# A change to a kernel

A Trainium2 kernel in raw Bass. Each change is traced through the code before it is run; then its result is given, and at the end why.

## The inputs

The reference program's inputs, by name, type and shape:

~~~text
L0_attn_hidden_states: float32 [4, 512, 512]
L0_attn_w_q_down: float32 [512, 192]
L0_attn_w_q_up_nope: float32 [192, 4096]
L0_attn_w_q_up_rope: float32 [192, 2048]
L0_attn_w_kv_down: float32 [512, 64]
L0_attn_w_k_rope: float32 [512, 64]
L0_attn_w_uk: float32 [4096, 64]
L0_attn_w_uv: float32 [4096, 64]
L0_attn_w_out: float32 [4096, 512]
L0_ffn_W_base: float32 [512, 512]
L0_ffn_b_base: float32 [512]
L0_ffn_lora_A: float32 [16, 8, 512]
L0_ffn_lora_B: float32 [16, 512, 8]
L0_ffn_router_W: float32 [16, 512]
L0_ffn_router_b: float32 [16]
L0_ffn_domain_prior: float32 [16]
L0_ffn_active: int32 [4]
~~~

## The kernel

This version passes the check below. Parts that the changes do not touch are left out, as marked.

~~~python
from contextlib import ExitStack
import numpy as np
import concourse.bass as bass
from concourse import mybir
F32 = mybir.dt.float32
F32R = mybir.dt.float32r
BF16 = mybir.dt.bfloat16
I32 = mybir.dt.int32
ALU = mybir.AluOpType
ACT = mybir.ActivationFunctionType
AX = mybir.AxisListType.X
P = 128
NB, S, D = 4, 512, 512
ST = S // P
KC = D // P
H = 32
QL, KVL, DN, DR, DV = 192, 64, 128, 64, 128
HD = KVL + DR
HALF = DR // 2
NE, R = 4, 8
NZ = NE * R
EPS_LN = 1e-5
EPS_PRIOR = 1e-12
LORA_SCALE = 16.0 / 8.0
SCORE_SCALE = float(np.float32(1.0) / np.sqrt(np.float32(DN + DR)))
MASKED = -1e30
PAIRS = H // 2
OH = D // 2
W0 = OH + NZ + NE
WB = W0 + OH
DC = QL + KVL + DR
UNITS = 5
BODY_PAIRS = 4
BODY = UNITS * BODY_PAIRS
BODIES = PAIRS // BODY_PAIRS
MEMBERS = (
    ((0, 3, 0),),
    ((1, 3, 0),),
    ((0, 2, 0), (0, 0, 384)),
    ((1, 2, 0), (1, 0, 384)),
    ((0, 1, 0), (1, 1, 256)),
)
RING = 4
T_LAG = 3
PV_SLOT = {0: 0, 2: 1, 3: 2}
PV_GROUP = (0, 0, 1, 1, 2)
ACT_BANKS = (0, 2, 4)
ACT_COPIES = (1, 1, 2, 2, 3)
DVE_COPIES = (0, 1, 1, 2, 2)
_INS = ["L0_attn_hidden_states", "L0_attn_w_q_down", "L0_attn_w_q_up_nope", "L0_attn_w_q_up_rope",
        "L0_attn_w_kv_down", "L0_attn_w_k_rope", "L0_attn_w_uk", "L0_attn_w_uv", "L0_attn_w_out",
        "L0_ffn_W_base", "L0_ffn_b_base", "L0_ffn_lora_A", "L0_ffn_lora_B", "L0_ffn_router_W",
        "L0_ffn_router_b", "L0_ffn_domain_prior", "L0_ffn_active"]
def rope_tables():
    f = np.float32
    freqs = f(1.0) / f(10000.0) ** (np.arange(0, DR, 2, dtype=f) / f(DR))
    wavelengths = f(2.0 * np.pi) / freqs
    ramp = np.clip((wavelengths / f(4096.0) - f(1.0)) / f(32.0 - 1.0), f(0.0), f(1.0))
    inv_freq = freqs / (f(1.0) - ramp + ramp * f(40.0))
    angle = np.arange(S, dtype=f)[:, None] * inv_freq[None, :]
    cos = np.cos(angle).astype(f).reshape(ST, P, HALF).transpose(1, 0, 2)
    sin = np.sin(angle).astype(f).reshape(ST, P, HALF).transpose(1, 0, 2)
    return np.ascontiguousarray(cos), np.ascontiguousarray(np.stack([sin, -sin], axis=2))
def build(nc, hidden, w_q_down, w_q_up_nope, w_q_up_rope, w_kv_down, w_k_rope, w_uk, w_uv, w_out,
          W_base, b_base, lora_A, lora_B, router_W, router_b, domain_prior, active,
          rope_cos, rope_sin, out):
    with ExitStack() as ctx:
        def sem(name):
            return ctx.enter_context(nc.semaphore(name))
# ... lines 70 to 72 left out
        def place(name, shape, dt, at=None):
# ... lines 74 to 78 left out
            assert where[0] <= sbuf_end, (name, where[0] - sbuf_end)
            return t
        wb_hi = place("wb_hi", [P, KC, WB], F32R)
        wb_lo = place("wb_lo", [P, KC, WB], F32R)
# ... lines 83 to 100 left out
        def columns(at, n):
            return small[:, at:at + n]
        prior_row = columns(9, 4)
        logit, neg_logit_max, logit_exp, logit_sum = columns(13, 4), columns(17, 1), columns(18, 4), columns(22, 1)
# ... lines 105 to 152 left out
        oT_hi = [place(f"oT_hi{i}", [P, S], F32R, rb) for i in range(2)]
        oT_lo = [place(f"oT_lo{i}", [P, S], F32R, rb) for i in range(2)]
        Y = [ctx.enter_context(nc.psum_tensor(f"Y{i}", [P, 2, 512], F32)) for i in range(2)]
        X = [ctx.enter_context(nc.psum_tensor(f"X{i}", [P, 512], F32)) for i in range(2)]
        Z = [ctx.enter_context(nc.psum_tensor(f"Z{i}", [P, 512], F32)) for i in range(2)]
        score_ps, probT_ps = X, Z
        o_ps, out_ps, q_ps, qT_ps = Y[0][:, 0, :], Y[0][:, 1, :], Y[1][:, 0, :], Y[1][:, 1, :]
        def f32(t):
            return t.bitcast(F32)
# ... lines 162 to 176 left out
        GATHERED = 5 * NE + 1
        def loop(eng, start, end):
            return nc.Fori(start, end, engines=(eng.engine,), hint_back_edge=True)
# ... lines 180 to 183 left out
        def first(i):
            return isinstance(i, int) and i == 0
        with nc.Block() as block:
# ... lines 187 to 229 left out
            @block.gpsimd
            def _(pool):
                pool.memset(ident[:], 0.0).then_inc(ident_set, 1)
                pool.memset(causal[:], 0.0).then_inc(ident_set, 1)
                pool.memset(ones, 1.0)
                pool.memset(minus_half, -0.5)
                pool.memset(up_nat[:], 0.0).then_inc(up_zeroed, 1)
                pool.wait_ge(ident_set, 2)
                pool.affine_select(out=ident[:], in_=ident[:], compare_op=ALU.not_equal, fill=1.0, base=0,
                                   pattern=[[-1, P]], channel_multiplier=1).then_inc(ident_set, 1)
                pool.affine_select(out=causal[:], in_=causal[:], compare_op=ALU.is_ge, fill=MASKED, base=0,
                                   pattern=[[-1, P]], channel_multiplier=1).then_inc(masks_set, 1)
                pool.wait_ge(ident_set, 3)
                pool.tensor_copy(ident_bf[:], ident[:]).then_inc(masks_set, 1)
            @block.scalar
            def _(act):
# ... lines 246 to 257 left out
                for c in range(KC):
                    act.wait_ge(ffnT_ps, c + 1)
                    nc.scalar.activation(wb_hi[:, c, 0:OH], Y[c % 2][:, 0, 0:OH], ACT.Copy)
                    nc.scalar.activation(wb_hi[:, c, W0:WB], Y[c % 2][:, 0, OH:D], ACT.Copy)
                    nc.scalar.activation(wb_hi[:, c, OH:W0], Y[c % 2][:, 1, 0:NZ + NE], ACT.Copy).then_inc(ffn_hi, 1)
                act.wait_ge(upT_ps, 1)
                nc.scalar.activation(lora_up[:], Z[0][:], ACT.Copy).then_inc(up_hi, 1)
                act.wait_ge(down_in, 48)
                nc.scalar.activation(wd_hi[:], down_nat[:], ACT.Copy).then_inc(down_hi_set, 1)
                act.wait_ge(qside_in, 64)
                nc.scalar.activation(wq1_hi[:, :, KVL:HD], rope_a[:], ACT.Copy)
                nc.scalar.activation(wq2[:, :, KVL:HD], rope_bb[:], ACT.Copy).then_inc(rope_hi_set, 1)
                def query_hi(g):
                    act.wait_ge(nopeT_ps, g + 1)
                    nc.scalar.activation(nopeT_a[:], X[0][:].rearrange("p (h q) -> p h q", h=4),
                                         ACT.Copy).then_inc(nopeTa_set, 1)
                    act.wait_ge(fold_ps, g + 1)
                    nc.scalar.activation(wq1_hi[:, bass.ds(4 * g, 4), 0:KVL],
                                         Z[1][:, 0:256].rearrange("p (h r) -> p h r", h=4), ACT.Copy)
                    nc.scalar.activation(wq2[:, bass.ds(4 * g, 4), 0:KVL],
                                         Z[1][:, 256:512].rearrange("p (h r) -> p h r", h=4),
                                         ACT.Copy).then_inc(fold_hi, 1)
                rounds(act, G4, query_hi)
                act.wait_ge(fold_lo, G4)
                def output_hi(i):
                    for j in range(2):
                        act.wait_ge(outw_ps, 2 * i + j + 1)
                        nc.scalar.activation(wo_hi[:, bass.ds(4 * i + 2 * j, 2), :], Y[j][:],
                                             ACT.Copy).then_inc(outw_hi, 1)
                rounds(act, G4 // 2, output_hi)
                act.wait_ge(prior_eps, 1)
# ... lines 289 to 347 left out
            def _(dve):
# ... lines 349 to 356 left out
                for c in range(KC):
                    dve.wait_ge(ffn_hi, c + 1)
                    nc.vector.tensor_tensor(wb_lo[:, c, 0:OH], Y[c % 2][:, 0, 0:OH], f32(wb_hi[:, c, 0:OH]), ALU.subtract)
                    nc.vector.tensor_tensor(wb_lo[:, c, W0:WB], Y[c % 2][:, 0, OH:D], f32(wb_hi[:, c, W0:WB]),
                                            ALU.subtract)
                    nc.vector.tensor_tensor(wb_lo[:, c, OH:W0], Y[c % 2][:, 1, 0:NZ + NE], f32(wb_hi[:, c, OH:W0]),
                                            ALU.subtract).then_inc(ffn_lo, 1)
                dve.wait_ge(up_hi, 1)
                nc.vector.tensor_tensor(lora_up[64:P, :], Z[0][64:P, :], f32(lora_up[64:P, :]),
                                        ALU.subtract).then_inc(up_lo, 1)
                dve.wait_ge(down_hi_set, 1)
                nc.vector.tensor_tensor(wd_lo[:], down_nat[:], f32(wd_hi[:]), ALU.subtract)
                dve.wait_ge(rope_hi_set, 1)
                nc.vector.tensor_tensor(wq1_lo[:, :, KVL:HD], rope_a[:], f32(wq1_hi[:, :, KVL:HD]), ALU.subtract)
                nc.vector.tensor_tensor(wq2[64:P, :, KVL:HD], rope_bb[64:P, :, :], f32(wq2[64:P, :, KVL:HD]), ALU.subtract)
                def query_lo(g):
                    dve.wait_ge(nopeT_ps, g + 1)
# ... lines 374 to 377 left out
                    nc.vector.tensor_tensor(wq1_lo[:, heads, 0:KVL],
                                            Z[1][:, 0:256].rearrange("p (h r) -> p h r", h=4),
                                            f32(wq1_hi[:, heads, 0:KVL]), ALU.subtract)
                    nc.vector.tensor_tensor(wq2[64:P, heads, 0:KVL],
                                            Z[1][64:P, 256:512].rearrange("p (h r) -> p h r", h=4),
                                            f32(wq2[64:P, heads, 0:KVL]), ALU.subtract).then_inc(fold_lo, 1)
                rounds(dve, G4, query_lo)
                def output_lo(i):
                    for j in range(2):
                        dve.wait_ge(outw_hi, 2 * i + j + 1)
                        pairs = bass.ds(4 * i + 2 * j, 2)
                        nc.vector.tensor_tensor(wo_lo[:, pairs, :], Y[j][:], f32(wo_hi[:, pairs, :]),
                                                ALU.subtract).then_inc(outw_lo, 1)
                rounds(dve, G4 // 2, output_lo)
                dve.wait_ge(prior_ln, 1)
# ... lines 393 to 406 left out
        probT_by_act, probT_by_dve = sem("probT_by_act"), sem("probT_by_dve")
        pv_done = sem("pv_done")
        oT_hi_set, oT_lo_set = sem("oT_hi_set"), sem("oT_lo_set")
        q_done, q_lat_set, q_rot_set, q_tok_set = sem("q_done"), sem("q_lat_set"), sem("q_rot_set"), sem("q_tok_set")
        qT_done, qT_hi_set, qT_lo_set = sem("qT_done"), sem("qT_hi_set"), sem("qT_lo_set")
        y_ps, y_added = sem("y_ps"), sem("y_added")
        def attention(b, slot_work, tail):
            for u in range(BODY):
                slot_work(0, u)
            with loop(b[1], 1, BODIES - 1) as g:
                for u in range(BODY):
                    slot_work(g, u)
            for u in range(BODY + tail):
                slot_work(BODIES - 1, u)
        def known(g, u, least):
            return not isinstance(g, int) or BODY * g + u >= least
        def within(g, u, most):
            return not isinstance(g, int) or BODY * g + u <= most
        def output_reads(b, g, p):
            if p % 2 == 1:
                return 32 * b + 4 * output_index(g, p) + ST
            return 32 * b + 4 * output_index(g, p - 1) + ST
        def output_index(g, p):
            return (BODY_PAIRS // 2) * g + (p - 3) // 2
        def copy_probT(eng, do, b, g, v):
            pair = 16 * b + BODY_PAIRS * g + v // UNITS
            eng.wait_ge(probT_done, 80 * b + BODY * g + v + 1)
            if known(g, v, RING):
                w = v - RING
                eng.wait_ge(pv_done, 3 * (16 * b + BODY_PAIRS * g + w // UNITS) + PV_GROUP[w % UNITS] + 1)
            if eng.engine == nc.scalar.engine:
                do.activation(probT[v % RING][:], probT_ps[v % 2][:], ACT.Copy).then_inc(probT_by_act, 1)
            else:
                do.tensor_copy(probT[v % RING][:], probT_ps[v % 2][:]).then_inc(probT_by_dve, 1)
        SLOTS = UNITS * PAIRS
        LAST_PAIR = PAIRS - 1
        with nc.Block() as block:
            @block.sync
            def _(sp):
                def sequence(b, last):
                    for t in range(ST):
                        sp.wait_ge(x_updated, 8 * b + 4 + t + 1)
                        sp.dma_start(out[bass.ds(b, 1), t * P:(t + 1) * P, :].rearrange("a p d -> (a p) d"),
                                     x_sb[:, t, :]).then_inc(x_out[t], 16)
                    for t in range(ST):
                        sp.wait_ge(x_out[t], 16 * (b + 1))
                        if not last:
                            sp.dma_start(x_sb[:, t, :], hidden[bass.ds(b + 1, 1), t * P:(t + 1) * P, :]
                                         .rearrange("a p d -> (a p) d")).then_inc(x_in[t], 16)
                with loop(sp, 0, NB - 1) as b:
                    sequence(b, False)
                sequence(NB - 1, True)
            @block.gpsimd
            def _(pool):
                def z_constants(after=None):
                    if after is not None:
                        pool.wait_ge(y_added, after)
                    for i in range(2):
                        pad = ident[:, 0:2 * (63 - NZ)].rearrange("p (a z) -> p a z", a=2)
                        nc.gpsimd.tensor_tensor(za[i][:, :, NZ + 1:64], pad, pad, ALU.subtract)
                        nc.gpsimd.tensor_tensor(za[i][:, :, NZ], ones, ones, ALU.mult)
                        last = nc.gpsimd.tensor_tensor(zT_lo[i][:], ident[:], ident[:], ALU.subtract)
                    last.then_inc(z_static, 1)
                def rough_deviations(two):
                    pool.wait_ge(var_set, two + 1)
                    nc.gpsimd.tensor_tensor(rough[:], var_eps[:], minus_half, ALU.pow).then_inc(rough_set, 1)
                z_constants()
                with loop(pool, 0, NB) as b:
                    for two in range(4):
                        rough_deviations(6 * b + two)
                    def halves(n, half):
                        m = 32 * b + 2 * n + half
                        pool.wait_ge(q_rot_set, m + 1)
                        rot = q_tok[:, :, :, KVL:HD].rearrange("p t h (k f) -> p (t h) k f", k=2)
                        nc.gpsimd.tensor_tensor(rot, rot, q_sin[:, :, ::-1, :], ALU.add).then_inc(q_tok_set, 1)
                    halves(0, 0)
                    halves(0, 1)
                    def work(g, u):
                        if known(g, u, 1) and within(g, u, SLOTS):
                            v = u - 1
                            n = 80 * b + BODY * g + v
                            pool.wait_ge(inv_sum_set, n + 1)
                            for m, (_, i, c) in enumerate(MEMBERS[v % UNITS]):
                                w = (i + 1) * P
                                last = nc.gpsimd.tensor_tensor(prob[v % RING][:, c:c + w], prob[v % RING][:, c:c + w],
                                                               inv_sum[:, v % RING, m:m + 1].broadcast_to([P, w]),
                                                               ALU.mult)
                            last.then_inc(prob_scaled, 1)
                        if u % UNITS in (0, 2) and within(g, u, UNITS * LAST_PAIR - 1):
                            halves(BODY_PAIRS * g + u // UNITS + 1, (u % UNITS) // 2)
                    attention((b, pool), work, 1)
                    z_constants(32 * (b + 1))
                    for two in range(4, 6):
                        rough_deviations(6 * b + two)
            @block.tensor
            def _(pe):
                def transpose_x(m, t):
                    pe.wait_ge(xn_set, m + 1)
                    for c in range(KC):
                        last = nc.tensor.transpose(X[t % 2][:, c * P:(c + 1) * P],
                                                   xn[t % 2][:, c * P:(c + 1) * P], ident[:])
                    last.then_inc(xT_ps, 1)
                def ffn(b, which):
                    def main(t):
                        m, f = 12 * b + 8 * which + t, 8 * b + 4 * which + t
                        pe.wait_ge(xT_hi_set, m + 1)
                        pe.wait_ge(xT_lo_set, m + 1)
                        if t >= 2:
                            pe.wait_ge(x_updated, f - 1)
                        for c in range(KC):
                            for j, (xt, w) in enumerate(((xT_hi, wb_hi), (xT_hi, wb_lo), (xT_lo, wb_hi))):
                                for half, (a, z) in enumerate(((0, W0), (W0, WB))):
                                    last = nc.tensor.matmul(Y[t % 2][:, half, 0:z - a], xt[t % 2][:, c, :], w[:, c, a:z],
                                                            start=(c == 0 and j == 0), stop=(c == KC - 1 and j == 2))
                        last.then_inc(ffn_ps, 1)
                    def lora(t):
                        f = 8 * b + 4 * which + t
                        pe.wait_ge(za_set, f + 1)
                        nc.tensor.transpose(Z[t % 2][:, 0:P], za[t % 2][:].rearrange("p a z -> p (a z)"),
                                            ident[:]).then_inc(zT_ps, 1)
                        pe.wait_ge(zT_hi_set, f + 1)
                        pe.wait_ge(zT_lo_set, f + 1)
                        for j, zt in enumerate((zT_hi, zT_lo)):
                            for half in range(2):
                                last = nc.tensor.matmul(Y[t % 2][:, half, 0:OH], zt[t % 2][:],
                                                        lora_up[:, half * OH:(half + 1) * OH],
                                                        start=False, stop=(j == 1), skip_group_check=True)
                        last.then_inc(y_done, 1)
                    transpose_x(12 * b + 8 * which, 0)
                    for t in range(ST):
                        if t + 1 < ST:
                            transpose_x(12 * b + 8 * which + t + 1, t + 1)
                        main(t)
                        if t:
                            lora(t - 1)
                    lora(ST - 1)
                def down_projection(b):
                    def main(t):
                        m = 12 * b + 4 + t
                        pe.wait_ge(xT_hi_set, m + 1)
                        pe.wait_ge(xT_lo_set, m + 1)
                        if t >= 2:
                            pe.wait_ge(down_set, 4 * b + t - 1)
                            pe.wait_ge(k_cos_set, 4 * b + t - 1)
                        else:
                            pe.wait_ge(x_updated, 8 * b + t + 3)
                        for c in range(KC):
                            for j, (xt, w) in enumerate(((xT_hi, wd_hi), (xT_hi, wd_lo), (xT_lo, wd_hi))):
                                last = nc.tensor.matmul(Y[t % 2][:, 0, 0:DC], xt[t % 2][:, c, :], w[:, c, :],
                                                        start=(c == 0 and j == 0), stop=(c == KC - 1 and j == 2))
                        last.then_inc(down_ps, 1)
                    def transposes(t):
                        pe.wait_ge(down_set, 4 * b + t + 1)
                        pe.wait_ge(k_rot_set, 4 * b + t + 1)
                        if t >= 2:
                            pe.wait_ge(ckT_hi, 4 * b + t - 1)
                            pe.wait_ge(ckT_lo, 4 * b + t - 1)
                        for a in range(3):
                            last = nc.tensor.transpose(Z[t % 2][:, a * P:(a + 1) * P], down[t % 2][:, a, :], ident[:])
                        last.then_inc(ckT_ps, 1)
                    transpose_x(12 * b + 4, 0)
                    for t in range(ST):
                        if t + 1 < ST:
                            transpose_x(12 * b + 4 + t + 1, t + 1)
                        main(t)
                        if t:
                            transposes(t - 1)
                    transposes(ST - 1)
                def q_products(b, n, half, opening):
                    m = 32 * b + 2 * n + half
                    if not opening:
                        pe.wait_ge(q_lat_set, m)
                        pe.wait_ge(q_rot_set, m)
                    cols = [w[:, bass.ds(2 * n, 2), :].rearrange("p h r -> p (h r)") for w in (wq1_hi, wq1_lo, wq2)]
                    for tt in range(2):
                        rows = slice((2 * half + tt) * P, (2 * half + tt + 1) * P)
                        parts = ((cq_hi[:, 0, rows], cols[0]), (cq_hi[:, 0, rows], cols[1]), (cq_lo[:, 0, rows], cols[0]),
                                 (cq_hi[:, 1, rows], cols[2]), (cq_lo[:, 1, rows], cols[2]))
                        for j, (c, w) in enumerate(parts):
                            last = nc.tensor.matmul(q_ps[:, tt * 256:(tt + 1) * 256], c, w, start=(j == 0), stop=(j == 4))
                    last.then_inc(q_done, 1)
                def q_transposes(b, n, half, opening):
                    m = 32 * b + 2 * n + half
                    pe.wait_ge(q_tok_set, m + 1)
                    pe.wait_ge(q_lat_set, m + 1)
                    if not opening:
                        pe.wait_ge(qT_hi_set, m)
                        pe.wait_ge(qT_lo_set, m)
                    for h in range(2):
                        for tt in range(2):
                            last = nc.tensor.transpose(qT_ps[:, (2 * h + tt) * P:(2 * h + tt + 1) * P],
                                                       q_tok[:, tt, h, :], ident[:])
                    last.then_inc(qT_done, 1)
                def scores(b, g, u):
                    n = 80 * b + BODY * g + u
                    pair = 16 * b + BODY_PAIRS * g + u // UNITS
                    if u % UNITS == 0:
                        pe.wait_ge(qT_hi_set, 2 * pair + 2)
                        pe.wait_ge(qT_lo_set, 2 * pair + 2)
                    if known(g, u, 2):
                        pe.wait_ge(prob_set, n - 1)
# ... lines 608 to 617 left out
                def bank_copies(b, g, v):
                    pair = 16 * b + BODY_PAIRS * g + v // UNITS
                    return 3 * pair + ACT_COPIES[v % UNITS], 2 * pair + DVE_COPIES[v % UNITS]
                def transpose_probs(b, g, v):
                    pe.wait_ge(prob_scaled, 80 * b + BODY * g + v + 1)
                    if known(g, v, 2):
                        by_act, by_dve = bank_copies(b, g, v - 2)
                        if (v - 2) % UNITS in ACT_BANKS:
# ... lines 626 to 633 left out
                def pv(b, g, p, group):
                    pair = 16 * b + BODY_PAIRS * g + p
                    banks = [k for k in range(UNITS) if PV_GROUP[k] == group]
                    by_act, by_dve = bank_copies(b, g, UNITS * p + banks[-1])
                    pe.wait_ge(probT_by_act, by_act)
                    pe.wait_ge(probT_by_dve, by_dve)
                    if group == 0 and known(g, UNITS * p, UNITS):
                        pe.wait_ge(oT_hi_set, pair)
                        pe.wait_ge(oT_lo_set, pair)
                    where = {}
                    for k in banks:
                        for h, i, c in MEMBERS[k]:
                            where[i, h] = (probT[(UNITS * p + k) % RING], c)
                    for i in sorted({i for i, _ in where}, reverse=True):
                        for j in range(i + 1):
                            for h in range(2):
                                src, c = where[i, h]
                                last = nc.tensor.matmul(o_ps[64 * h:64 * h + 64, i * P:(i + 1) * P], ckv[:, j, :],
                                                        src[:, c + j * P:c + (j + 1) * P], start=(j == 0), stop=(j == i),
                                                        tile_position=(0, 64 * h))
                    last.then_inc(pv_done, 1)
                def output(b, g, two, t):
                    n = 32 * b + 4 * two + t
                    if t == 0:
                        pe.wait_ge(oT_hi_set, 16 * b + 2 * two + 2)
                        pe.wait_ge(oT_lo_set, 16 * b + 2 * two + 2)
                    if not (isinstance(two, int) and two == 0 and t == 0):
                        pe.wait_ge(y_added, n)
                    rows = slice(t * P, (t + 1) * P)
                    for k in range(2):
                        w_hi, w_lo = (w[:, bass.ds(2 * two + k, 1), :].rearrange("p a o -> p (a o)")
                                      for w in (wo_hi, wo_lo))
                        for j, (o, w) in enumerate(((oT_hi, w_hi), (oT_hi, w_lo), (oT_lo, w_hi))):
                            last = nc.tensor.matmul(out_ps, o[k][:, rows], w, start=(k == 0 and j == 0),
                                                    stop=(k == 1 and j == 2))
                    last.then_inc(y_ps, 1)
                with loop(pe, 0, NB) as b:
                    ffn(b, 0)
                    down_projection(b)
                    pe.wait_ge(ckT_hi, 4 * (b + 1))
                    pe.wait_ge(ckT_lo, 4 * (b + 1))
                    q_products(b, 0, 0, True)
                    q_transposes(b, 0, 0, True)
                    q_products(b, 0, 1, False)
                    q_transposes(b, 0, 1, False)
                    def work(g, u):
                        k, p = u % UNITS, u // UNITS
                        if within(g, u, SLOTS - 1):
                            scores(b, g, u)
                        if known(g, u, T_LAG) and within(g, u, SLOTS - 1 + T_LAG):
                            transpose_probs(b, g, u - T_LAG)
                        queries = within(g, u, UNITS * LAST_PAIR - 1)
                        n = BODY_PAIRS * g + p + 1
                        if k in (0, 2) and queries:
                            q_products(b, n, k // 2, False)
                        if k in PV_SLOT and known(g, u, UNITS):
                            pv(b, g, p - 1, PV_SLOT[k])
                        if p % 2 == 1 and k < ST and known(g, u, 3 * UNITS):
                            output(b, g, output_index(g, p), k)
                        if k in (1, 3) and queries:
                            q_transposes(b, n, k // 2, False)
                    attention((b, pe), work, UNITS)
                    for t in range(ST):
                        output(b, BODIES - 1, PAIRS // 2 - 1, t)
                    ffn(b, 1)
            @block.scalar
            def _(act):
                def xT_high(m, t):
                    act.wait_ge(xT_ps, m + 1)
                    nc.scalar.activation(xT_hi[t % 2][:].rearrange("p c q -> p (c q)"), X[t % 2][:],
                                         ACT.Copy).then_inc(xT_hi_set, 1)
                def ffn(b, which):
                    m0, f0 = 12 * b + 8 * which, 8 * b + 4 * which
                    xT_high(m0, 0)
                    xT_high(m0 + 1, 1)
                    for t in range(ST):
                        act.wait_ge(max_set, f0 + t + 1)
                        nc.scalar.activation(logit_exp, logit, ACT.Exp, bias=neg_logit_max, scale=1.0,
                                             accum_out=logit_sum).then_inc(logit_exp_set, 1)
                        if t + 2 < ST:
                            xT_high(m0 + t + 2, t + 2)
                        act.wait_ge(zT_ps, f0 + t + 1)
                        nc.scalar.activation(zT_hi[t % 2][:], Z[t % 2][:, 0:P], ACT.Copy).then_inc(zT_hi_set, 1)
                def down_projection(b):
                    m0 = 12 * b + 4
                    xT_high(m0, 0)
                    xT_high(m0 + 1, 1)
                    for t in range(ST):
                        act.wait_ge(k_cos_set, 4 * b + t + 1)
                        if t >= 2:
                            act.wait_ge(ckT_ps, 4 * b + t - 1)
                        flat = down[t % 2][:].rearrange("p a r -> p (a r)")
                        nc.scalar.activation(flat[:, 0:QL], Y[t % 2][:, 0, 0:QL], ACT.Copy)
                        nc.scalar.activation(flat[:, QL:2 * P + KVL], Y[t % 2][:, 0, P:QL + KVL], ACT.Copy)
                        nc.scalar.activation(ckv[:, t, :], Y[t % 2][:, 0, QL:QL + KVL], ACT.Copy).then_inc(down_set, 1)
                        if t + 2 < ST:
                            xT_high(m0 + t + 2, t + 2)
                        rows = slice(t * P, (t + 1) * P)
                        act.wait_ge(ckT_ps, 4 * b + t + 1)
                        nc.scalar.activation(cq_hi[:, :, rows], Z[t % 2][:, 0:2 * P].rearrange("p (a q) -> p a q", a=2),
                                             ACT.Copy)
                        nc.scalar.activation(kT_hi[:, rows], Z[t % 2][:, 2 * P:3 * P], ACT.Copy,
                                             scale=SCORE_SCALE).then_inc(ckT_hi, 1)
                def q_latent(b, n, half):
                    m = 32 * b + 2 * n + half
                    act.wait_ge(q_rot_set, m + 1)
                    if not (isinstance(n, int) and n == 0 and half == 0):
                        act.wait_ge(qT_done, m)
                    nc.scalar.activation(q_tok[:, :, :, 0:KVL].rearrange("p t h r -> p (t h) r"),
                                         q_ps.rearrange("p (a r) -> p a r", r=HD)[:, :, 0:KVL],
                                         ACT.Copy).then_inc(q_lat_set, 1)
                def qT_high(b, n, half, par):
                    act.wait_ge(qT_done, 32 * b + 2 * n + half + 1)
                    nc.scalar.activation(qT_hi[par][:, :, half * 256:(half + 1) * 256],
                                         qT_ps.rearrange("p (h q) -> p h q", h=2), ACT.Copy).then_inc(qT_hi_set, 1)
                with loop(act, 0, NB) as b:
                    ffn(b, 0)
                    down_projection(b)
                    for half in range(2):
                        q_latent(b, 0, half)
                        qT_high(b, 0, half, 0)
                    def work(g, u):
                        k, p = u % UNITS, u // UNITS
                        pair = 16 * b + BODY_PAIRS * g + p
                        if within(g, u, SLOTS - 1):
                            n = 80 * b + BODY * g + u
                            act.wait_ge(neg_max_set, n + 1)
                            if known(g, u, RING):
                                act.wait_ge(probT_done, n - RING + 1)
                            for m, (_, i, c) in enumerate(MEMBERS[k]):
                                w = (i + 1) * P
                                last = nc.scalar.activation(prob[u % RING][:, c:c + w], score_ps[u % 2][:, c:c + w],
                                                            ACT.Exp, bias=neg_max[:, u % RING, m:m + 1], scale=1.0,
                                                            accum_out=row_sum[:, u % RING, m:m + 1])
                            last.then_inc(prob_set, 1)
                        v = u - T_LAG
                        if known(g, u, T_LAG) and within(g, u, SLOTS - 1 + T_LAG) and v % UNITS in ACT_BANKS:
                            copy_probT(act, nc.scalar, b, g, v)
                        if within(g, u, UNITS * LAST_PAIR - 1):
                            n1 = BODY_PAIRS * g + p + 1
                            if k in (1, 3):
                                q_latent(b, n1, k // 2)
                            if k in (2, 4):
                                qT_high(b, n1, k // 2 - 1, (p + 1) % 2)
                        if k == 3 and known(g, u, UNITS):
                            act.wait_ge(pv_done, 3 * pair)
                            if known(g, u, 3 * UNITS):
                                act.wait_ge(y_ps, output_reads(b, g, p))
                            nc.scalar.activation(oT_hi[(p - 1) % 2][:], o_ps, ACT.Copy).then_inc(oT_hi_set, 1)
                    attention((b, act), work, UNITS)
                    ffn(b, 1)
            @block.vector
            def _(dve):
                def deviations(m, two, t, loaded=None):
                    for k in range(2):
                        if loaded is not None:
                            dve.wait_ge(x_in[t + k], loaded)
                        nc.vector.bn_stats(stats[:, k, :], x_sb[:, t + k, :]).then_inc(stats_set, 1)
                    mean_e, dev_e, mean_o, dev_o = stats[:, :, 1], stats[:, :, 2], stats[:, :, 4], stats[:, :, 5]
                    dve.wait_ge(stats_set, m + 2)
                    nc.vector.tensor_tensor(mean[:], mean_e, mean_o, ALU.add)
                    nc.vector.tensor_tensor(gap[:], mean_e, mean_o, ALU.subtract)
                    nc.vector.tensor_tensor(devs[:], dev_e, dev_o, ALU.add).then_inc(aggr_set, 1)
                    dve.wait_ge(aggr_set, 3 * two + 1)
                    nc.vector.tensor_scalar(mean[:], mean[:], 0.5, None, ALU.mult)
                    nc.vector.tensor_scalar(devs[:], devs[:], 1.0 / D, EPS_LN, ALU.mult, ALU.add)
                    nc.vector.tensor_tensor(gap[:], gap[:], gap[:], ALU.mult).then_inc(aggr_set, 1)
                    dve.wait_ge(aggr_set, 3 * two + 2)
# ... lines 802 to 813 left out
                def norm(m, t):
                    if t >= 2:
                        dve.wait_ge(xT_ps, m - 1)
                    nc.vector.tensor_scalar(xn[t % 2][:], x_sb[:, t, :], mean[:, t % 2:t % 2 + 1], rstd[:, t % 2:t % 2 + 1],
                                            ALU.subtract, ALU.mult).then_inc(xn_set, 1)
                def xT_low(m, t):
                    dve.wait_ge(xT_hi_set, m + 1)
                    nc.vector.tensor_tensor(xT_lo[t % 2][:].rearrange("p c q -> p (c q)"), X[t % 2][:],
                                            f32(xT_hi[t % 2][:]).rearrange("p c q -> p (c q)"),
                                            ALU.subtract).then_inc(xT_lo_set, 1)
                def ffn(b, which):
                    m0, f0 = 12 * b + 8 * which, 8 * b + 4 * which
                    loaded = None if which else 16 * (b + 1)
                    deviations(m0, 6 * b + 4 * which, 0, loaded)
                    norm(m0, 0)
                    norm(m0 + 1, 1)
                    xT_low(m0, 0)
                    xT_low(m0 + 1, 1)
                    dve.wait_ge(z_static, b + 1 + which)
                    for t in range(ST):
                        f = f0 + t
                        dve.wait_ge(ffn_ps, f + 1)
                        nc.vector.tensor_tensor(logit, Y[t % 2][:, 0, OH + NZ:W0], prior_row,
                                                ALU.add).then_inc(logit_set, 1)
                        dve.wait_ge(logit_set, f + 1)
                        nc.vector.reduce_max(neg_logit_max, logit, AX, negate=True).then_inc(max_set, 1)
                        if t == 0:
                            deviations(m0 + 2, 6 * b + 4 * which + 1, 2, loaded)
                        if t + 2 < ST:
                            norm(m0 + t + 2, t + 2)
                        dve.wait_ge(logit_exp_set, f + 1)
                        nc.vector.reciprocal(inv_logit_sum, logit_sum).then_inc(sum_inv_set, 1)
                        dve.wait_ge(sum_inv_set, f + 1)
                        nc.vector.tensor_scalar(alpha, logit_exp, inv_logit_sum, LORA_SCALE,
                                                ALU.mult, ALU.mult).then_inc(alpha_set, 1)
                        dve.wait_ge(alpha_set, f + 1)
                        if t >= 2:
                            dve.wait_ge(zT_ps, f - 1)
                        gate = alpha.unsqueeze(2).broadcast_to([P, NE, R])
                        for half in range(2):
                            last = nc.vector.tensor_tensor(za[t % 2][:, half, 0:NZ].rearrange("p (e r) -> p e r", e=NE),
                                                           Y[t % 2][:, 0, OH:OH + NZ].rearrange("p (e r) -> p e r", e=NE),
                                                           gate, ALU.mult)
                        last.then_inc(za_set, 1)
                        if t + 2 < ST:
                            xT_low(m0 + t + 2, t + 2)
                        dve.wait_ge(zT_hi_set, f + 1)
                        nc.vector.tensor_tensor(zT_lo[t % 2][0:64, :], Z[t % 2][0:64, 0:P], f32(zT_hi[t % 2][0:64, :]),
                                                ALU.subtract).then_inc(zT_lo_set, 1)
                        dve.wait_ge(y_done, f + 1)
                        row = x_sb[:, t, :].rearrange("p (a o) -> p a o", a=2)
                        nc.vector.scalar_tensor_tensor(out=row, in0=Y[t % 2][:, :, 0:OH], scalar=0.5, in1=row,
                                                       op0=ALU.mult, op1=ALU.add).then_inc(x_updated, 1)
                def down_projection(b):
                    m0 = 12 * b + 4
                    dve.wait_ge(x_updated, 8 * b + 2)
                    deviations(m0, 6 * b + 2, 0)
                    norm(m0, 0)
                    norm(m0 + 1, 1)
                    xT_low(m0, 0)
                    xT_low(m0 + 1, 1)
                    for t in range(ST):
                        d = 4 * b + t
                        dve.wait_ge(down_ps, d + 1)
                        if t >= 2:
                            dve.wait_ge(ckT_ps, d - 1)
                        key = Y[t % 2][:, 0, QL + KVL:DC].rearrange("p (k f) -> p k f", k=2)
                        rot = down[t % 2][:, 2, KVL:HD].rearrange("p (k f) -> p k f", k=2)
                        nc.vector.tensor_tensor(rot, key, cos_sb[:, t, :].unsqueeze(1).broadcast_to([P, 2, HALF]), ALU.mult)
                        nc.vector.tensor_tensor(k_sin[:], key, sin_sb[:, t, :, :], ALU.mult).then_inc(k_cos_set, 1)
                        dve.wait_ge(k_cos_set, d + 1)
                        nc.vector.tensor_tensor(rot, rot, k_sin[:, ::-1, :], ALU.add).then_inc(k_rot_set, 1)
                        if t == 0:
                            dve.wait_ge(x_updated, 8 * b + 4)
                            deviations(m0 + 2, 6 * b + 3, 2)
                        if t + 2 < ST:
                            norm(m0 + t + 2, t + 2)
                            xT_low(m0 + t + 2, t + 2)
                        rows = slice(t * P, (t + 1) * P)
                        dve.wait_ge(ckT_hi, d + 1)
                        nc.vector.tensor_tensor(cq_lo[:, 0, rows], Z[t % 2][:, 0:P], f32(cq_hi[:, 0, rows]), ALU.subtract)
                        nc.vector.tensor_tensor(cq_lo[0:64, 1, rows], Z[t % 2][0:64, P:2 * P], f32(cq_hi[0:64, 1, rows]),
                                                ALU.subtract)
                        nc.vector.scalar_tensor_tensor(out=kT_lo[:, rows], in0=Z[t % 2][:, 2 * P:3 * P], scalar=SCORE_SCALE,
                                                       in1=f32(kT_hi[:, rows]), op0=ALU.mult,
                                                       op1=ALU.subtract).then_inc(ckT_lo, 1)
                def q_rotary(b, n, half):
                    m = 32 * b + 2 * n + half
                    dve.wait_ge(q_done, m + 1)
                    if not (isinstance(n, int) and n == 0 and half == 0):
                        dve.wait_ge(qT_done, m)
                    for tt in range(2):
                        t = 2 * half + tt
                        q = q_ps[:, tt * 256:(tt + 1) * 256].rearrange("p (h r) -> p h r", h=2)[:, :, KVL:HD] \
                            .rearrange("p h (k f) -> p h k f", k=2)
                        nc.vector.tensor_tensor(q_tok[:, tt, :, KVL:HD].rearrange("p h (k f) -> p h k f", k=2), q,
                                                cos_sb[:, t, :].unsqueeze(1).unsqueeze(1).broadcast_to([P, 2, 2, HALF]),
                                                ALU.mult)
                        last = nc.vector.tensor_tensor(q_sin[:, 2 * tt:2 * tt + 2, :, :], q,
                                                       sin_sb[:, t, :, :].unsqueeze(1).broadcast_to([P, 2, 2, HALF]),
                                                       ALU.mult)
                    last.then_inc(q_rot_set, 1)
                def qT_low(b, n, half, par):
                    dve.wait_ge(qT_hi_set, 32 * b + 2 * n + half + 1)
                    at = slice(half * 256, (half + 1) * 256)
                    nc.vector.tensor_tensor(qT_lo[par][:, :, at], qT_ps.rearrange("p (h q) -> p h q", h=2),
                                            f32(qT_hi[par][:, :, at]), ALU.subtract).then_inc(qT_lo_set, 1)
                def inverse_sums(b, g, v):
                    n = 80 * b + BODY * g + v
                    dve.wait_ge(prob_set, n + 1)
                    k = len(MEMBERS[v % UNITS])
                    nc.vector.reciprocal(inv_sum[:, v % RING, 0:k], row_sum[:, v % RING, 0:k]).then_inc(inv_sum_set, 1)
                def add_output(b, two, t):
                    dve.wait_ge(y_ps, 32 * b + 4 * two + t + 1)
                    nc.vector.tensor_tensor(x_sb[:, t, :], out_ps, x_sb[:, t, :], ALU.add).then_inc(y_added, 1)
                with loop(dve, 0, NB) as b:
                    ffn(b, 0)
                    down_projection(b)
                    for half in range(2):
                        q_rotary(b, 0, half)
                        qT_low(b, 0, half, 0)
                    def work(g, u):
                        k, p = u % UNITS, u // UNITS
                        pair = 16 * b + BODY_PAIRS * g + p
                        if within(g, u, SLOTS - 1):
                            dve.wait_ge(scores_ps, 80 * b + BODY * g + u + 1)
                            for m, (_, i, c) in enumerate(MEMBERS[k]):
                                last = nc.vector.reduce_max(neg_max[:, u % RING, m:m + 1],
                                                            score_ps[u % 2][:, c:c + (i + 1) * P], AX, negate=True)
                            last.then_inc(neg_max_set, 1)
                        if known(g, u, 1) and within(g, u, SLOTS):
                            inverse_sums(b, g, u - 1)
                        v = u - T_LAG
                        if known(g, u, T_LAG) and within(g, u, SLOTS - 1 + T_LAG) and v % UNITS not in ACT_BANKS:
                            copy_probT(dve, nc.vector, b, g, v)
                        if within(g, u, UNITS * LAST_PAIR - 1):
                            n1 = BODY_PAIRS * g + p + 1
                            if k in (2, 4):
                                qT_low(b, n1, k // 2 - 1, (p + 1) % 2)
                            if k in (0, 2):
                                q_rotary(b, n1, k // 2)
                        if k == 3 and known(g, u, UNITS):
                            dve.wait_ge(oT_hi_set, pair)
                            nc.vector.tensor_tensor(oT_lo[(p - 1) % 2][:], o_ps, f32(oT_hi[(p - 1) % 2][:]),
                                                    ALU.subtract).then_inc(oT_lo_set, 1)
                        if p % 2 == 1 and k < ST and known(g, u, 3 * UNITS):
                            add_output(b, output_index(g, p), k)
                    attention((b, dve), work, UNITS)
                    for t in range(ST):
                        add_output(b, PAIRS // 2 - 1, t)
                    ffn(b, 1)
def kernel(**inputs):
    import numpy as _np
    import concourse.bacc as _bacc
    from concourse import mybir as _mybir
    from concourse.bass_utils import run_bass_kernel_spmd as _run
    nc = _bacc.Bacc("TRN2", target_bir_lowering=False, num_devices=1)
    arrays, args = {}, []
    for name in _INS:
        a = _np.ascontiguousarray(inputs[name])
        arrays[f"in_{name}_dram"] = a
        args.append(nc.dram_tensor(f"in_{name}_dram", a.shape, _mybir.dt.from_np(a.dtype), kind="ExternalInput").ap())
    for name, a in zip(("rope_cos", "rope_sin"), rope_tables()):
        arrays[f"in_{name}_dram"] = a
        args.append(nc.dram_tensor(f"in_{name}_dram", a.shape, F32, kind="ExternalInput").ap())
    args.append(nc.dram_tensor("out_0_dram", (NB, S, D), F32, kind="ExternalOutput").ap())
    build(nc, *args)
    r = _run(nc, [arrays], core_ids=[0])
    return r.results[0]["out_0_dram"]
~~~

## The check

Each version is built for the chip and then run in the instruction-level simulator with its race detector on. The run must end, and the outputs must be finite and agree with the reference within bounds. A version can fail by a data race, a semaphore race, a deadlock, NaN or inf, wrong values, a read of memory that it has not written, or a refusal by the build. The simulator fills memory that was never written with NaN and refuses most reads of bytes that still belong to an earlier tile.

## Change 1, to the kernel above

~~~diff
--- before.py
+++ after.py
@@ -42,8 +42,10 @@
 )
 RING = 4
 T_LAG = 3
-PV_SLOT = {0: 0, 2: 1, 3: 2}
+PV_SLOT = {1: 0, 3: 1, 4: 2}
 PV_GROUP = (0, 0, 1, 1, 2)
+OUT_SLOT = {0: 0, 1: 1, 2: 2, 4: 3}
+TAIL = UNITS + 1
 ACT_BANKS = (0, 2, 4)
 ACT_COPIES = (1, 1, 2, 2, 3)
 DVE_COPIES = (0, 1, 1, 2, 2)
@@ -422,10 +424,6 @@
             return not isinstance(g, int) or BODY * g + u >= least
         def within(g, u, most):
             return not isinstance(g, int) or BODY * g + u <= most
-        def output_reads(b, g, p):
-            if p % 2 == 1:
-                return 32 * b + 4 * output_index(g, p) + ST
-            return 32 * b + 4 * output_index(g, p - 1) + ST
         def output_index(g, p):
             return (BODY_PAIRS // 2) * g + (p - 3) // 2
         def copy_probT(eng, do, b, g, v):
@@ -482,8 +480,8 @@
                     halves(0, 0)
                     halves(0, 1)
                     def work(g, u):
-                        if known(g, u, 1) and within(g, u, SLOTS):
-                            v = u - 1
+                        if within(g, u, SLOTS - 1):
+                            v = u
                             n = 80 * b + BODY * g + v
                             pool.wait_ge(inv_sum_set, n + 1)
                             for m, (_, i, c) in enumerate(MEMBERS[v % UNITS]):
@@ -494,7 +492,7 @@
                             last.then_inc(prob_scaled, 1)
                         if u % UNITS in (0, 2) and within(g, u, UNITS * LAST_PAIR - 1):
                             halves(BODY_PAIRS * g + u // UNITS + 1, (u % UNITS) // 2)
-                    attention((b, pool), work, 1)
+                    attention((b, pool), work, 0)
                     z_constants(32 * (b + 1))
                     for two in range(4, 6):
                         rough_deviations(6 * b + two)
@@ -688,11 +686,11 @@
                             q_products(b, n, k // 2, False)
                         if k in PV_SLOT and known(g, u, UNITS):
                             pv(b, g, p - 1, PV_SLOT[k])
-                        if p % 2 == 1 and k < ST and known(g, u, 3 * UNITS):
-                            output(b, g, output_index(g, p), k)
+                        if p % 2 == 1 and k in OUT_SLOT and known(g, u, 3 * UNITS) and within(g, u, SLOTS - 1):
+                            output(b, g, output_index(g, p), OUT_SLOT[k])
                         if k in (1, 3) and queries:
                             q_transposes(b, n, k // 2, False)
-                    attention((b, pe), work, UNITS)
+                    attention((b, pe), work, TAIL)
                     for t in range(ST):
                         output(b, BODIES - 1, PAIRS // 2 - 1, t)
                     ffn(b, 1)
@@ -746,6 +744,11 @@
                     act.wait_ge(qT_done, 32 * b + 2 * n + half + 1)
                     nc.scalar.activation(qT_hi[par][:, :, half * 256:(half + 1) * 256],
                                          qT_ps.rearrange("p (h q) -> p h q", h=2), ACT.Copy).then_inc(qT_hi_set, 1)
+                def oT_high(b, g, p):
+                    act.wait_ge(pv_done, 3 * (16 * b + BODY_PAIRS * g + p - 1))
+                    if known(g, UNITS * p, 4 * UNITS):
+                        act.wait_ge(y_ps, 32 * b + ST * ((BODY_PAIRS // 2) * g + (p - 4) // 2) + ST)
+                    nc.scalar.activation(oT_hi[p % 2][:], o_ps, ACT.Copy).then_inc(oT_hi_set, 1)
                 with loop(act, 0, NB) as b:
                     ffn(b, 0)
                     down_projection(b)
@@ -754,7 +757,14 @@
                         qT_high(b, 0, half, 0)
                     def work(g, u):
                         k, p = u % UNITS, u // UNITS
-                        pair = 16 * b + BODY_PAIRS * g + p
+                        n1 = BODY_PAIRS * g + p + 1
+                        queries = within(g, u, UNITS * LAST_PAIR - 1)
+                        if k == 0 and known(g, u, 2 * UNITS):
+                            oT_high(b, g, p)
+                        if k in (2, 4) and queries:
+                            qT_high(b, n1, k // 2 - 1, (p + 1) % 2)
+                        if k in (1, 3) and queries:
+                            q_latent(b, n1, k // 2)
                         if within(g, u, SLOTS - 1):
                             n = 80 * b + BODY * g + u
                             act.wait_ge(neg_max_set, n + 1)
@@ -769,18 +779,7 @@
                         v = u - T_LAG
                         if known(g, u, T_LAG) and within(g, u, SLOTS - 1 + T_LAG) and v % UNITS in ACT_BANKS:
                             copy_probT(act, nc.scalar, b, g, v)
-                        if within(g, u, UNITS * LAST_PAIR - 1):
-                            n1 = BODY_PAIRS * g + p + 1
-                            if k in (1, 3):
-                                q_latent(b, n1, k // 2)
-                            if k in (2, 4):
-                                qT_high(b, n1, k // 2 - 1, (p + 1) % 2)
-                        if k == 3 and known(g, u, UNITS):
-                            act.wait_ge(pv_done, 3 * pair)
-                            if known(g, u, 3 * UNITS):
-                                act.wait_ge(y_ps, output_reads(b, g, p))
-                            nc.scalar.activation(oT_hi[(p - 1) % 2][:], o_ps, ACT.Copy).then_inc(oT_hi_set, 1)
-                    attention((b, act), work, UNITS)
+                    attention((b, act), work, TAIL)
                     ffn(b, 1)
             @block.vector
             def _(dve):
@@ -934,31 +933,30 @@
                         qT_low(b, 0, half, 0)
                     def work(g, u):
                         k, p = u % UNITS, u // UNITS
-                        pair = 16 * b + BODY_PAIRS * g + p
+                        n1 = BODY_PAIRS * g + p + 1
+                        queries = within(g, u, UNITS * LAST_PAIR - 1)
+                        if k in (2, 4) and queries:
+                            qT_low(b, n1, k // 2 - 1, (p + 1) % 2)
                         if within(g, u, SLOTS - 1):
                             dve.wait_ge(scores_ps, 80 * b + BODY * g + u + 1)
                             for m, (_, i, c) in enumerate(MEMBERS[k]):
                                 last = nc.vector.reduce_max(neg_max[:, u % RING, m:m + 1],
                                                             score_ps[u % 2][:, c:c + (i + 1) * P], AX, negate=True)
                             last.then_inc(neg_max_set, 1)
-                        if known(g, u, 1) and within(g, u, SLOTS):
-                            inverse_sums(b, g, u - 1)
+                        if k == 0 and known(g, u, 2 * UNITS):
+                            dve.wait_ge(oT_hi_set, 16 * b + BODY_PAIRS * g + p - 1)
+                            nc.vector.tensor_tensor(oT_lo[p % 2][:], o_ps, f32(oT_hi[p % 2][:]),
+                                                    ALU.subtract).then_inc(oT_lo_set, 1)
                         v = u - T_LAG
                         if known(g, u, T_LAG) and within(g, u, SLOTS - 1 + T_LAG) and v % UNITS not in ACT_BANKS:
                             copy_probT(dve, nc.vector, b, g, v)
-                        if within(g, u, UNITS * LAST_PAIR - 1):
-                            n1 = BODY_PAIRS * g + p + 1
-                            if k in (2, 4):
-                                qT_low(b, n1, k // 2 - 1, (p + 1) % 2)
-                            if k in (0, 2):
-                                q_rotary(b, n1, k // 2)
-                        if k == 3 and known(g, u, UNITS):
-                            dve.wait_ge(oT_hi_set, pair)
-                            nc.vector.tensor_tensor(oT_lo[(p - 1) % 2][:], o_ps, f32(oT_hi[(p - 1) % 2][:]),
-                                                    ALU.subtract).then_inc(oT_lo_set, 1)
-                        if p % 2 == 1 and k < ST and known(g, u, 3 * UNITS):
-                            add_output(b, output_index(g, p), k)
-                    attention((b, dve), work, UNITS)
+                        if within(g, u, SLOTS - 1):
+                            inverse_sums(b, g, u)
+                        if k in (0, 2) and queries:
+                            q_rotary(b, n1, k // 2)
+                        if p % 2 == 1 and k in OUT_SLOT and known(g, u, 3 * UNITS) and within(g, u, SLOTS - 1):
+                            add_output(b, output_index(g, p), OUT_SLOT[k])
+                    attention((b, dve), work, TAIL)
                     for t in range(ST):
                         add_output(b, PAIRS // 2 - 1, t)
                     ffn(b, 1)
~~~

### Trace

1. The diff, hunk by hunk.
 - Constants: `PV_SLOT` becomes `{1: 0, 3: 1, 4: 2}`; `OUT_SLOT` and `TAIL` = 6 are new.
 - `output_reads` is removed.
 - Pool: scales `prob` for v = u instead of u - 1; tail 1 becomes 0.
 - PE: `pv` and `output` move slots (banks Y[0][:,0] and Y[0][:,1]); tail is `TAIL`.
 - ACT: new `oT_high` at k == 0 (`oT_hi`, `pv_done`, `y_ps`); `qT_high` and `q_latent` move ahead of the exp; the old block at k == 3 goes.
 - DVE: `qT_low` moves first, `oT_lo` to k == 0, `inverse_sums(b, g, u)` loses its lag, `add_output` uses `OUT_SLOT`.

2. Names. `UNITS` is defined above `TAIL`. The removed `pair` in the ACT and DVE `work` has no remaining reader there: the exp block uses its own `n`. The only printed caller of `output_reads` went with it. No new operand or buffer appears: the `oT_hi`/`oT_lo` copies keep their old shapes, PSUM to SBUF, which suits both engines.

3. Do the moved `pv` calls follow the transposes they need? In slot 5p+1 group 0 of pair p-1 needs banks v = 5p-5 and 5p-4, transposed in slots 5p-2 and 5p-1. Group 1 in slot 5p+3 needs 5p-3 and 5p-2, transposed in 5p and 5p+1. Group 2 in slot 5p+4 needs 5p-1, transposed in 5p+2. The copies sit in the same slots as the transposes, so each precedes its `pv`. For p = 0 inside a body, `pv(b, g, -1, 0)` asks for `bank_copies` at -4, giving -4//5 = -1 and remainder 1. Ring index (-5+k)%4 agrees across bodies because 20 is a multiple of 4.

4. Does later `pv` starve the four `probT` buffers? `copy_probT` for v waits on the group holding w = v-4:
 - v = 5p (slot 5p+3): w is bank 1, group 0, issued in slot 5p+1.
 - v = 5p+1 (slot 5p+4): w = 5p-3, group 1, slot 5p+3.
 - v = 5p+2 (slot 5p+5): w = 5p-2, group 1, slot 5p+3.
 - v = 5p+3 (slot 5p+6): w = 5p-1, group 2, slot 5p+4.
 - v = 5p+4 (slot 5p+7): w = 5p, next group 0, slot 5p+6.
 
 All waits point to an earlier slot. PE's transpose of v needs the copy of v-2, issued two slots before its own. The rest of `transpose_probs` is left out. There is no cycle in the printed waits.

5. `oT_high` values. In slot 5p it waits `pv_done` for 3*(16b+4g+p-1), meaning pairs through p-2 are complete; pair p-2 ended in slot 5p-1. It writes `oT_hi[p % 2]`, the parity of p-2. After it, `oT_hi_set` is p-1 in the batch. `pv` of pair p-1 in slot 5p+1 waits for exactly `pair` = p-1 on both `oT_hi_set` and `oT_lo_set`, so `o_ps` is not overwritten early. DVE waits for the same p-1, so ACT and DVE do not read that bank together.

6. Can `oT_hi` be overwritten before `output` has read it? Output `two` reads pairs 2two and 2two+1 at p = 2two+3.
 - p = 4: pair 2 replaces pair 0, wait `y_ps` ≥ 4.
 - p = 5: pair 3 replaces pair 1, (5-4)//2 = 0, wait 4.
 - p = 6 (g = 1, p = 2): 2 + (-2)//2 = 1, wait 8; pair 2 belongs to output 1.
 - g = 1, p = 3: (-1)//2 = -1, again 8, for pair 3.
 - g = 3, p = 5: 6+0, wait 28; pair 13 belongs to output 6.
 
 Outputs run in slots k = 0, 1, 2, 4 of the odd p, so the wanted one ends by slot 5p-1 of the next pair. For p = 2 and 3 at the start of a later batch no `y_ps` wait exists, but the previous batch's outputs precede this batch's `pv` on PE. The Trainium skill's TensorE page states that matmuls complete in program order, so `pv_done` covers them. `oT_lo` inherits the order through `oT_hi_set`.

7. Output against its new neighbours. In slot 15 PE issues scores(15), transposes(12), q_products, then output 0, t = 0, which waits for `oT_hi_set` and `oT_lo_set` ≥ 2. ACT supplies the first at the head of slot 15 after `pv_done` ≥ 6. DVE supplies the second after reduce_max(15), which needs only scores(15), issued earlier on PE. `add_output` ends DVE's slot. t = 1 waits `y_added` from that slot, t = 2 from slot 16, t = 3 in slot 19 from slot 17. Both sides use the same `OUT_SLOT` condition, so the counts match. A repeated add to `x_sb[:, t, :]` is ordered through `y_added`, PE and `y_ps`.

8. Could the lag-free `inverse_sums` close a cycle? In slot u DVE waits for exp(u). ACT needs `neg_max_set` from reduce_max(u), earlier on DVE, and `probT_done` of u-4, from PE slot u-1. ACT's head items need PE slot u-1 or DVE slot u-1: `oT_high` as above, `q_latent` the `q_rotary` of k = 0 or 2, `qT_high` the transpose of k = 1 or 3. DVE's probT copies at k = 1 and 4 need transposes that PE issues ahead of `pv` and `output`. Pool scale(u) then follows `inv_sum_set`, and its `halves` waits on `q_rotary`, placed after `inverse_sums` on DVE. No edge points backwards.

9. Reuse of the small rings. exp(u) overwrites `row_sum` and `prob` after `probT_done` for u-4, which implies `prob_scaled` and so `inv_sum_set` for u-4. `inv_sum[u%4]` is written after `prob_set` for u and so after Pool's scale of u-4. `neg_max[u%4]` is written after scores(u), which waited for exp(u-2); the rest of `scores` is left out.

10. Query chain. `qT_low` at the head of k = 2 waits for `qT_high` at ACT's head; both use transposes from k = 1. PE's next scores(5p+5) needs both halves, copied at k = 2 and k = 4. `qT_hi[(p+1) % 2]` was last read by scores of pair p-1, earlier on PE than the `qT_done` being waited for. `q_latent` waits for `q_rot_set`, so ACT and DVE read `q_ps` in turn. This order survives the move.

11. Last trips, g = 3. Slots 80 to 85 are u = 20 to 25. Copies of v = 77, 78, 79 fall in 80, 81, 82; v = 79 waits for group 0 of pair 15, in slot 81. Groups follow in 81, 83, 84. `oT` copies run in 80 (pair 14) and 85 (pair 15), making 16 per batch. At u = 25, p = 5 is odd, but `within(g, u, SLOTS - 1)` stops output. The closing output 7 waits for 16, the exact total. Pool's 20 slots per body cover all 80 units, so tail 0 loses none.

12. Batch end. `ffn(b, 1)` reuses Y[0] after output waited on `oT_lo_set` and after DVE's last `add_output`, which precedes the `xT_lo_set` that PE awaits. X banks are free because DVE waited for exp(79).

13. Weighing. Nothing printed fails. The riskiest new access is the `oT_hi[p % 2]` overwrite in slot 5p; `act.wait_ge(y_ps, ...)` in `oT_high` closes it, and `pv`'s waits for `oT_hi_set` and `oT_lo_set` close the `o_ps` reuse. The forecast is that this version passes, with some doubt left by the hidden parts of `scores` and `transpose_probs`.

Verdict before the run: it passes the check (chance of passing: 90 in 100).

### Result

The version passed the check.

## Why change 1 passed

A near version failed with a data race:

~~~text
PsumBankConflict: PSUM bank conflict (core 0): DVE READ(Y0) and the earlier PE WRITE(Y0) both use PSUM bank 1, partitions 0-31, and nothing orders them: the earlier instruction is PE instruction #2169 and engine DVE is only synchronized with PE instructions through #2166.
Prior Instruction I-4023 :  PE Matmult out=[dt.float32@Y0_set+512:[[1024, 128], [1, 512]]] in=[dt.float32r@wo_hi_69_set+7168:[[8192, 128], [1, 512]], dt.float32r@oT_lo0_132_set:[[512, 128], [1, 128]]] start_tensor_calc=False stop_tensor_calc=False tile_size=(128, 128) tile_position=(0, 0) 
[cut]
~~~

From that version to this one:

~~~diff
--- before.py
+++ after.py
@@ -687,5 +687,5 @@
                         if k in PV_SLOT and known(g, u, UNITS):
                             pv(b, g, p - 1, PV_SLOT[k])
-                        if p % 2 == 1 and k in OUT_SLOT and known(g, u, 3 * UNITS):
+                        if p % 2 == 1 and k in OUT_SLOT and known(g, u, 3 * UNITS) and within(g, u, SLOTS - 1):
                             output(b, g, output_index(g, p), OUT_SLOT[k])
                         if k in (1, 3) and queries:
@@ -955,5 +955,5 @@
                         if k in (0, 2) and queries:
                             q_rotary(b, n1, k // 2)
-                        if p % 2 == 1 and k in OUT_SLOT and known(g, u, 3 * UNITS):
+                        if p % 2 == 1 and k in OUT_SLOT and known(g, u, 3 * UNITS) and within(g, u, SLOTS - 1):
                             add_output(b, output_index(g, p), OUT_SLOT[k])
                     attention((b, dve), work, TAIL)
~~~

The easiest place to break is the sixth tail slot. `TAIL = UNITS + 1` exists so that `k == 0` at u = 25 can copy pair 15 into `oT_hi` and `oT_lo`. There p = 5 is odd and `OUT_SLOT` contains k = 0, so without a bound `output(b, g, output_index(g, p), ...)` runs with index 6 + 1 = 7 and t = 0. The closing loop then issues output 7, t = 0 again. The original tail of `UNITS` ended at u = 24, where p = 4 is even. That protected the same unbounded condition.

`within(g, u, SLOTS - 1)` gives 60 + 25 = 85 > 79 and stops the extra call on PE and DVE.

The near version lacked it on both engines. In batch 0 its second t = 0 product waits for `y_added` only at 28, which the first had already met, so PE rewrites `out_ps` without waiting for the first add. Both t = 0 `add_output` calls wait only for `y_ps` at 29, which the first product meets. The message fits: the write is to Y0 + 512, `out_ps`, with `wo_hi` at 7168 = 14 * 512 and `oT_lo0`, the third matmul of output 7, t = 0. PE #2169 is three past #2166, likely the last matmul of the first copy. The DVE read is cut; it is the first of the two t = 0 adds, which does not wait for the second product.

The rule, from the message: a DVE read and a PE write of one PSUM bank and quadrant need an order.

The trace in hindsight. The forecast was right. Step 11 decided it: it ran u = 25, found p odd, and closed it with `within(g, u, SLOTS - 1)`, exactly the lines the near version lacks. Steps 4, 5 and 6 close the ring and `oT` reuse with values that recount correctly. Steps 4 and 9 leaned partly on the hidden parts of `transpose_probs` and `scores`. The pass settles that doubt for the simulator only; a chip run is not run. Step 13 ranked the `oT_hi` overwrite as riskiest, while the near version broke at the doubled output.

To carry over. When a software-pipelined tail is lengthened for one stage, evaluate every other stage's condition at the added slot, and check that none repeats work which a closing loop also issues under the same semaphore counts.
